# Patch embedding, latent-key attention and slot-routed expert-head attention for image batches

A Trainium2 kernel in raw Bass, and a series of changes to it. Each change is traced through the code, then its result is given.

The kernel embeds 17 tokens for each of 128 images, runs a first attention whose keys and values come from latents in `lat`, and then a second attention over padded (image, head) pairs. The second attention takes `NV` = 10 steps of 14 tiles in two halves `r`: PE forms the projections, scores and weighted sums in fixed PSUM banks, and ACT and DVE evacuate them, the projections as fp16 high and low parts. Pool duplicates the keys (`keys_twice`), splits the softmax weights (`split_weights`) and spreads them into block-diagonal matrices `bd`. SP, ACT and Pool issue the DMAs that store the pair results and gather them back. Each engine runs its own program, buffers alternate on `v % 2`, and explicit semaphore counts order every exchange.

## The inputs

The reference program's inputs, by name, type and shape:

~~~text
x: float32 [128, 3, 64, 64]
cls_tok: float32 [1, 1, 256]
L0_tok_W: float32 [256, 768]
L0_tok_b: float32 [256]
L0_tok_pos_emb: float32 [16, 256]
L0_attn_wq: float32 [256, 256]
L0_attn_wk_a: float32 [64, 256]
L0_attn_wk_b: float32 [256, 64]
L0_attn_wv_a: float32 [64, 256]
L0_attn_wv_b: float32 [256, 64]
L0_attn_wo: float32 [256, 256]
L0_ffn_Wq: float32 [256, 1024]
L0_ffn_bq: float32 [1024]
L0_ffn_Wk: float32 [256, 1024]
L0_ffn_bk: float32 [1024]
L0_ffn_Wv: float32 [256, 1024]
L0_ffn_bv: float32 [1024]
L0_ffn_Wr: float32 [256, 16]
L0_ffn_br: float32 [16]
L0_ffn_Wo: float32 [256, 256]
L0_ffn_bo: float32 [256]
~~~

## The kernel

This version passes the check below. Parts that the changes do not touch are left out, as marked.

~~~python
from contextlib import ExitStack
import concourse.bass as bass
from concourse import mybir
ALU = mybir.AluOpType
ACT = mybir.ActivationFunctionType
AX_X = mybir.AxisListType.X
F32 = mybir.dt.float32
F16 = mybir.dt.float16
I32 = mybir.dt.int32
P = 128
B = 128
D = 256
KT = D // P
NPATCH = 16
NTOK = NPATCH + 1
PDIM = 768
PKT = PDIM // P
NH1, HD1 = 16, 16
NE, HD2 = 16, 64
NSLOT = 4
EPS = 1e-5
BANK = 512
QROW = 32
IPG = P // QROW
NGRP = B // IPG
CHUNKS = [[0]] + [[4 * c + 1 + i for i in range(4)] for c in range(NPATCH // 4)]
UG = 2
UI = UG * IPG
NU = NGRP // UG
HH = NH1 // 2
ROWH = HH * NTOK
TP = IPG
NTILE = (B * NSLOT + NE * (TP - 1)) // TP
GR = 7
GU = 2 * GR
PU = GU * TP
NV = NTILE // GU
NPAIR = NTILE * TP
assert NV * GU == NTILE
TCOL = TP * NTOK
SLOTS = 3 * GR
WHEAD = 2 * KT * 192
PITCH = QROW * HD2
XS, WS = 16.0, 64.0
ROUND = 2.0 ** 23
CONSTS = {}
_at = 0
CST_FIRST = 0
for _name, _n in (("ident", P), ("own_head", HH), ("even", 1), ("odd", 1), ("eps", 1), ("eps_scaled", 1), ("cos", D), ("sin", D),
# ... lines 50 to 53 left out
    if _name == "sin":
        CST_FIRST = _at
NCONST = _at
def free(ap, *dims):
    return bass.AP(ap.tensor, ap.offset, [tuple(ap.ap[0])] + [tuple(d) for d in dims])
def flat(ap):
    return ap.rearrange("p a b -> p (a b)")
def build(nc, a, out, pair_rows):
    with ExitStack() as ctx:
        padded_rows = nc.dram_tensor("padded_rows", (NPAIR * QROW, HD2), F32, kind="Internal").ap()
        wsplit = nc.dram_tensor("wsplit", (NE, P, WHEAD), F16, kind="Internal").ap()
        def sb(name, cols, dt=F32):
            return ctx.enter_context(nc.sbuf_tensor(name, [P, cols], dt))
        def sem(name):
            return ctx.enter_context(nc.semaphore(name))
# ... lines 69 to 79 left out
        og2 = r1[:, 0:NTOK * D].rearrange("p (n d) -> p n d", n=NTOK)
        wst = r1[:, 0:4 * 1536].rearrange("p (s n) -> p s n", s=4)
        r2 = sb("r2", 6144)
        tokw = r2[:, 0:PKT * D].rearrange("p (k d) -> p k d", k=PKT)
        xn = r2[:, 1536:1536 + 8 * D].rearrange("p (r d) -> p r d", r=8)
        xnT = r2[:, 3584:3584 + 2 * KT * 512].rearrange("p (u k n) -> p u k n", u=2, k=KT)
        latk = r2[:, 5632:6144]
        v2 = r2[:, 0:1792].bitcast(F16).rearrange("p (u x g d) -> p u x g d", u=2, x=2, g=GU)
        o2 = r2[:, 1792:3584].rearrange("p (u g d) -> p u g d", u=2, g=GU)
        p2 = r2[:, 3584:4480].rearrange("p (u g q) -> p u g q", u=2, g=GU)
        p2T = r2[:, 4480:5376].rearrange("p (u g q) -> p u g q", u=2, g=GU)
        r3 = sb("r3", 2 * 2 * B * NTOK + B * QROW)
        qr = r3[:, 0:2 * B * NTOK].rearrange("p (f n) -> p f n", f=2)
        oT = qr
        kr = r3[:, 4352:8704].rearrange("p (f n) -> p f n", f=2)
        lat = r3[:, 8704:8704 + B * QROW]
        p1 = lat[:, 0:2048].rearrange("p (u b q) -> p u b q", u=2, b=32)
        p1T = lat[:, 2048:4096].rearrange("p (u b q) -> p u b q", u=2, b=32)
        _xg = 2 * KT * PU * QROW
        xg = r3[:, 0:_xg].bitcast(F16).rearrange("p (u k n) -> p u k n", u=2, k=2 * KT)
# ... lines 100 to 149 left out
        ps = ctx.enter_context(nc.psum_tensor("ps", [P, 8 * BANK], F32))
        def bank(i, lo=0, hi=BANK):
            return ps[:, i * BANK + lo:i * BANK + hi]
        def const(name):
            lo, hi = CONSTS[name]
            return cst[:, lo:hi]
# ... lines 156 to 164 left out
        b_split = sem("b_split")
        gap_clear = sem("gap_clear")
        bd_clear = sem("bd_clear")
        picked = sem("picked")
        bd_ready = sem("bd_ready")
        ps_clear = sem("ps_clear")
        lat_clear = sem("lat_clear")
# ... lines 172 to 182 left out
        rotated = sem("rotated")
        proj_in = sem("proj_in")
        proj_act = sem("proj_act")
        proj_dve = sem("proj_dve")
        lat_in = sem("lat_in")
        lat_ready = sem("lat_ready")
        latk_ready = sem("latk_ready")
        v_in = sem("v_in")
        v_act = sem("v_act")
        v_dve = sem("v_dve")
        kx0_ready = sem("kx0_ready")
        kx1_ready = sem("kx1_ready")
        s_done = sem("s_done")
# ... lines 196 to 268 left out
        def turned_pairs(c):
            return sum(-(-len(x) // 2) for x in CHUNKS[:c + 1])
        NPROJ = 4 * len(CHUNKS)
        HALF_PROJ = NPROJ // 2
        def pair_rows_of(v, j):
            return bass.AP(padded_rows.tensor, (v * PU + j) * PITCH, [(HD2, QROW), (IPG * PITCH, GU), (1, HD2)])
        LATE = 5 * 16
        FIRST_PART = 3
        def slot_of(t):
            return t % SLOTS
        def part_of(t):
            at, i = divmod(t, GR)
            return at % 3 * 2 + (i >= FIRST_PART)
        def landed(t):
            at, i = divmod(t, GR)
            return 16 * (at // 3 + 1) * (GR - FIRST_PART if i >= FIRST_PART else FIRST_PART)
        def fill_bank(at):
            return at % 4 if at < NFILL else at % 2
        def turn_bank(k, i):
            return i % 2 if k else i
        def turned_heads(k, i, x):
            lo, n = P * BATCHES[i][0], P * len(BATCHES[i])
            return ogT1[:, i % 2, x, 0:n] if k else ogT0[:, x, lo:lo + n]
        BATCHES = [list(range(n, min(n + 4, NTOK))) for n in range(0, NTOK, 4)]
        WO_BANKS = 6
        OG_FIRST = 4
        NFILL = 8
        FILL_ACT = [0, 2, 4, 6, 7]
        FILL_DVE = [1, 3, 5]
        def fill_tokens(f):
            return (NTOK // 2 + 1) * (f % 2), NTOK // 2 + 1 - f % 2
        block = ctx.enter_context(nc.Block())
        @block.sync
        def _(sp):
            def load(name, dst, src):
                sp.dma_start(dst, src).then_inc(ld[name], 16)
            load("cls", h[:, 0, :], a["cls"].partition_broadcast(P))
            load("tokw", tokw, a["tokw"])
            def patches(i):
                load(f"x0_{i}", xT[:, 0, :, P * i:P * i + P], a["x"][0, :, :, P * i:P * i + P])
# ... lines 309 to 353 left out
            def store_pairs(v, j):
                sp.dma_start(pair_rows_of(v, j), o2[QROW * j:QROW * j + QROW, v % 2])\
                    .then_inc(o2_stored[v % 2], 16)
            for v in range(NV):
                head = heads_of(v)
# ... lines 359 to 368 left out
            STORES = ((0, 4), (4, 8), (8, 12), (12, 15), (15, 17))
# ... lines 370 to 374 left out
        def _(pool):
            pool.memset(lat, 0.0).then_inc(lat_clear, 1)
            pool.memset(braw[:, :], 0.0).then_inc(b_clear, 1)
            pool.wait_ge(ld["tokb"], 16)
            pool.wait_ge(ld["pos0"], 16)
            def bias(n):
                pool.tensor_tensor(h[:, n, :], h[:, n, :], tokb[:, :], ALU.add).then_inc(hb_ready, 1)
# ... lines 382 to 419 left out
            def low_half(n):
                pool.wait_ge(xh_ready, n + 1)
                pool.tensor_tensor(xl[:, n, :], xs[:, n % 2, :], xh[:, n, :], ALU.subtract).then_inc(xl_ready, 1)
# ... lines 423 to 430 left out
            clear_gaps(0)
            pool.memset(free(q2[:, 0, 0, NTOK:], *gaps), 0.0).then_inc(gap_clear, 1)
            pool.memset(k2l32, 0.0).then_inc(gap_clear, 1)
            pool.memset(free(p2[:, 0, 0, NTOK:], (QROW, 2 * GU), (1, QROW - NTOK)), 0.0).then_inc(gap_clear, 1)
            for u in range(2):
                pool.memset(free(bd[:, u, 0, 0, NTOK:], *gaps), 0.0).then_inc(bd_clear, 1)
            clear_gaps(1)
            pool.wait_ge(ld["late"], LATE)
            def add_bias(n):
                pool.tensor_tensor(h[:, n, :], h[:, n, :], bo[:, :], ALU.add).then_inc(hbo_ready, 1)
            def biased(v):
                return min(NTOK, max(0, 2 * (v - 1)))
            def keys_twice(v, r):
                pool.wait_ge(k2_ready, 2 * v + r + 1)
                if v >= 2:
                    pool.wait_ge(s2_done, 2 * (v - 1))
                if r == 0 and v == 0:
                    pool.wait_ge(xg_clear, 4)
                    pool.wait_ge(bd_clear, 2)
                elif r == 1 and v >= 1:
                    pool.wait_ge(bd_ready, 4 * v)
                elif r == 0 and biased(v):
                    pool.wait_ge(hbo_ready, biased(v))
                else:
                    pool.wait_ge(k2_twice, 2 * v + r)
                lo, n = GR * TCOL * r, GR * TCOL
                pool.tensor_copy(k2[0:HD2, v % 2, lo:lo + n], k2[HD2:P, v % 2, lo:lo + n]).then_inc(k2_twice, 1)
            def split_weights(v):
                pool.wait_ge(p2T_ready, v + 1)
                used = lambda x: free(p2Tx[:, v % 2, x], (QROW, GU), (1, NTOK))
                full = free(p2T[:, v % 2], (QROW, GU), (1, NTOK))
                if v >= 2:
                    pool.wait_ge(bd_ready, 4 * (v - 1))
                pool.wait_ge(k2_twice, min(2 * v + 3, 2 * NV))
                pool.tensor_copy(used(0), full).then_inc(pT_high, 1)
                pool.wait_ge(pT_high, v + 1)
                pool.tensor_tensor(used(1), full, used(0), ALU.subtract).then_inc(pT_low, 1)
            def block_diagonal(v, r, x):
                if x:
                    pool.wait_ge(pT_low, v + 1)
                elif v >= 2:
                    pool.wait_ge(pv2_done, 2 * (v - 2) + r + 1)
                pool.tensor_tensor(free(bd[:, v % 2, x, GR * r, :], (P, GR), (QROW, IPG), (1, NTOK)),
                                   free(p2Tx[:, v % 2, x, GR * r], (QROW, GR), (0, IPG), (1, NTOK)),
                                   free(quad[:, :], (0, GR), (1, IPG), (0, NTOK)), ALU.mult).then_inc(bd_ready, 1)
            pool.wait_ge(made, 2)
            for v in range(NV + 1):
                if v < NV:
                    keys_twice(v, 0)
                if v >= 1:
                    split_weights(v - 1)
                    for r in range(2):
                        for x in range(2):
                            block_diagonal(v - 1, r, x)
                if v < NV:
                    keys_twice(v, 1)
                    if v >= 1:
                        pool.wait_ge(k2_twice, 2 * v + 2)
                    for n in range(biased(v), biased(v + 1)):
                        add_bias(n)
            for i in range(2):
                pool.wait_ge(o2_stored[i], len(range(i, NV, 2)) * IPG * 16)
            pool.wait_ge(idx_ready, 1)
            for s in range(NSLOT):
                pool.indirect_dma_start(og[:, s, :], None, padded_rows,
                                        bass.IndirectOffsetOnAxis(ap=idx[:, s:s + 1], axis=0))\
                    .then_inc(og_ready[s], 16)
        @block.scalar
        def _(act):
            def turned(c, k):
                i = (turned_pairs(c - 1) if c else 0) + k
                act.wait_ge(xn_turned, i + 1)
                if c >= 2:
                    act.wait_ge(proj_in, 4 * (c - 2) + 2)
                    act.wait_ge(lat_in, c - 1)
                n = min(2, len(CHUNKS[c]) - 2 * k) * P
                nc.scalar.activation(free(xnT[:, c % 2, 0, 2 * P * k:], (512, KT), (1, n)),
                                     free(bank(2 + k), (256, KT), (1, n)), ACT.Copy).then_inc(xnT_ready, 1)
            def project_out(r):
                act.wait_ge(proj_in, r + 1)
                chunk = CHUNKS[r // 4]
                nc.scalar.activation(free((qr if r % 4 < 2 else kr)[:, r % 2, chunk[0]:], (1, len(chunk)), (NTOK, B)),
                                     free(bank(4 + r % 4), (P, len(chunk)), (1, P)), ACT.Copy).then_inc(proj_act, 1)
            act.wait_ge(ld["cst"], 16)
            act.wait_ge(lat_clear, 1)
            def deviation(n):
                act.wait_ge(mv_ready, n + 1)
                nc.scalar.activation(sd[:, n:n + 1], mv[:, n, 1:2], ACT.Sqrt, bias=const("eps")).then_inc(sd_ready, 1)
            def latents_out(c):
                chunk = CHUNKS[c]
                act.wait_ge(lat_in, c + 1)
                for g in range(UG):
                    nc.scalar.activation(
                        free(lat[:, chunk[0] + P * g:], (1, len(chunk)), (QROW * UI, NU), (QROW, IPG)),
                        free(bank(2, g), (P, len(chunk)), (UI, NU), (UG, IPG)), ACT.Copy).then_inc(lat_ready, 1)
            def split_high(s):
                act.wait_ge(ld[f"w{s}"], 16)
# ... lines 528 to 530 left out
            deviation(0)
            for c in range(1, len(CHUNKS) + 1):
                positions = CHUNKS[c] if c < len(CHUNKS) else []
                for n in positions[:3]:
# ... lines 535 to 555 left out
            def v1_out(r):
                act.wait_ge(v_in, r + 1)
                nc.scalar.activation(free(v1[:, 2 * r, :], (1, BANK)), bank(4 + r % 4), ACT.Copy).then_inc(v_act, 1)
# ... lines 559 to 618 left out
            def fill_out(v, f):
                at = NFILL * v + f
                act.wait_ge(fill_done, at + 1)
                if v >= 2 and f == 0:
                    act.wait_ge(v2_in, 2 * (v - 1))
                    act.wait_ge(qk_done, 2 * (v - 1))
                first, n = fill_tokens(f)
                nc.scalar.activation(free(xg[:, v % 2, f // 2, first:], (QROW, PU), (1, n)),
                                     free(bank(fill_bank(at)), (1, PU), (PU, n)), ACT.Copy).then_inc(fill_act, 1)
            def q_out(v, r):
                act.wait_ge(qk_done, 2 * v + r + 1)
                if v < 2:
                    act.wait_ge(gap_clear, 1)
                else:
                    act.wait_ge(s2_done, 2 * (v - 1))
                    act.wait_ge(q2_low, 2 * (v - 1))
                nc.scalar.activation(free(q2[0:HD2, v % 2, GR * r, :], (P, GR), (QROW, IPG), (1, NTOK)),
                                     free(bank(2 + r)[0:HD2], (TCOL, GR), (NTOK, IPG), (1, NTOK)), ACT.Copy,
                                     scale=1 / (XS * WS)).then_inc(q2_ready, 1)
            def k_high(v, r):
                act.wait_ge(qk_done, 2 * v + r + 1)
                if v >= 2:
                    act.wait_ge(s2_done, 2 * (v - 1))
                    act.wait_ge(k2_twice, 2 * (v - 1))
                lo, n = GR * TCOL * r, GR * TCOL
                nc.scalar.activation(k2[HD2:P, v % 2, lo:lo + n], bank(2 + r, 0, n)[HD2:P], ACT.Copy,
                                     scale=1 / (XS * WS)).then_inc(k2_ready, 1)
            def v_out(v, r):
                act.wait_ge(v2_in, 2 * v + r + 1)
                if v >= 2:
                    act.wait_ge(pv2_done, 2 * (v - 1))
                    act.wait_ge(v2_low, 2 * (v - 1))
                nc.scalar.activation(free(v2[:, v % 2, 0, GR * r, :], (1, GR * HD2)), bank(4, 0, GR * HD2), ACT.Copy,
                                     scale=1 / (XS * WS)).then_inc(v2_ready, 1)
            def pick(v):
                act.wait_ge(s2_done, 2 * (v + 1))
                if v >= 2:
                    act.wait_ge(p2T_ready, v - 1)
                    act.wait_ge(rs2_ready, v - 1)
                for j in range(IPG):
                    rows = slice(QROW * j, QROW * j + QROW)
                    nc.scalar.activation(free(p2[rows, v % 2, 0, :], (GR * QROW, 2), (QROW, GR), (1, NTOK)),
                                         free(bank(5, NTOK * j)[rows], (BANK, 2), (TCOL, GR), (1, NTOK)),
                                         ACT.Copy).then_inc(picked, 1)
            def exponent(v):
                act.wait_ge(sub2_done, v + 1)
                nc.scalar.activation(p2[:, v % 2, :, 0:NTOK], p2[:, v % 2, :, 0:NTOK], ACT.Exp,
                                     scale=HD2 ** -0.5).then_inc(exp2_done, 1)
            for f in FILL_ACT:
                fill_out(0, f)
            for v in range(NV):
                def next_fill(f):
                    if v + 1 < NV:
                        fill_out(v + 1, f)
                if v >= 1:
                    pick(v - 1)
                q_out(v, 0)
                k_high(v, 0)
                next_fill(0)
                if v >= 1:
                    exponent(v - 1)
                v_out(v, 0)
                next_fill(2)
                q_out(v, 1)
                k_high(v, 1)
                next_fill(4)
                v_out(v, 1)
                next_fill(6)
                next_fill(7)
            pick(NV - 1)
            exponent(NV - 1)
            act.wait_ge(ld["late"], LATE)
            nc.scalar.activation(free(wo2x[:, 0, 0, :], (1, KT * D)), free(wo2[:, 0, :], (1, KT * D)), ACT.Copy,
                                 scale=WS).then_inc(wo2_high, 1)
            act.wait_ge(o2_ready, 2 * NV)
            for j in range(IPG // 2, IPG):
                act.dma_start(pair_rows_of(NV - 1, j), o2[QROW * j:QROW * j + QROW, (NV - 1) % 2])\
                    .then_inc(o2_stored[(NV - 1) % 2], 16)
            for k in range(KT):
                s = 2 * k + 1
# ... lines 699 to 703 left out
                for i, batch in enumerate(BATCHES):
                    e = len(BATCHES) * k + i
                    act.wait_ge(og_turned, e + 1)
                    if k == 1 and i >= 2:
                        act.wait_ge(wo2_done, BATCHES[i - 2][-1] + 1)
                    n = P * len(batch)
# ... lines 710 to 712 left out
        def _(dve):
# ... lines 714 to 731 left out
                                  ALU.subtract, ALU.mult).then_inc(xn_ready, 1)
            def project_out(r):
                dve.wait_ge(proj_in, r + 1)
                chunk = CHUNKS[r // 4]
                dve.tensor_copy(free((qr if r % 4 < 2 else kr)[:, r % 2, chunk[0]:], (1, len(chunk)), (NTOK, B)),
                                free(bank(4 + r % 4), (P, len(chunk)), (1, P))).then_inc(proj_dve, 1)
            def latents_out(c):
                dve.wait_ge(lat_ready, UG * (c + 1))
                if c >= 1:
                    dve.wait_ge(proj_in, 4 * c)
                chunk = CHUNKS[c]
                dve.tensor_copy(free(latk, (P, len(chunk)), (1, P)),
                                free(lat[:, chunk[0]:], (1, len(chunk)), (QROW, B))).then_inc(latk_ready, 1)
            def split_low(s):
                dve.wait_ge(w_high, s + 1)
                own = slice(NE // 2 * (s % 2), NE // 2 * (s % 2 + 1))
                dve.scalar_tensor_tensor(out=wring[:, own, s // 2, 1, :],
                                         in0=wst[:, s, :].rearrange("p (e d) -> p e d", e=NE // 2), scalar=WS,
                                         in1=wring[:, own, s // 2, 0, :], op0=ALU.mult, op1=ALU.subtract)\
                    .then_inc(w_low, 1)
# ... lines 752 to 754 left out
            for c in range(1, len(CHUNKS) + 1):
                if c < len(CHUNKS):
                    for n in CHUNKS[c]:
                        norm_stats(n)
                        if n != CHUNKS[c][0]:
                            norm_out(n - 1)
                        elif c >= 2:
                            project_out(4 * (c - 2) + 3)
                    norm_out(CHUNKS[c][-1])
                else:
                    project_out(4 * (c - 2) + 3)
                project_out(4 * (c - 1) + 1)
                latents_out(c - 1)
                if c == 3:
                    split_low(0)
                if c == 4:
                    split_low(1)
                    split_low(2)
            project_out(4 * (len(CHUNKS) - 1) + 3)
            split_low(3)
            dve.wait_ge(b_high, 1)
# ... lines 776 to 778 left out
            def v_out(r):
                dve.wait_ge(v_in, r + 1)
                dve.tensor_copy(free(v1[:, 2 * r, :], (1, BANK)), bank(4 + r % 4)).then_inc(v_dve, 1)
# ... lines 782 to 784 left out
            def scores(u):
                return free(bank(2 * (u % 2)), (BANK, 2), (NTOK, 16), (1, NTOK))
            def soft_in(u):
                dve.wait_ge(s_done, u + 1)
                dve.tensor_reduce(mx[:, u % 2, :], scores(u), AX_X, ALU.max).then_inc(mx_ready, 1)
                dve.wait_ge(mx_ready, u + 1)
                if u >= 2:
                    dve.wait_ge(p1T_ready, u - 1)
                dve.tensor_tensor(free(p1[:, u % 2], (512, 2), (32, 16), (1, NTOK)), scores(u),
                                  free(mx[:, u % 2, :], (16, 2), (1, 16), (0, NTOK)),
                                  ALU.subtract).then_inc(sub_done, 1)
            dve.wait_ge(v_in, NGRP // 4)
            for i in range(NU + 3):
# ... lines 798 to 804 left out
                if i < NU:
                    soft_in(i)
                if i == 0:
                    v_out(9)
# ... lines 809 to 836 left out
            def residual(n):
                dve.wait_ge(wo1_done, n + 1)
                dve.tensor_tensor(h[:, n, :], bank(n % 4, 0, D), h[:, n, :], ALU.add).then_inc(h2_ready, 1)
            def moments(n):
                dve.wait_ge(h2_ready, n + 1)
                dve.bn_stats(stats[:, NTOK + n, :], h[:, n, :]).then_inc(st2_ready, 1)
# ... lines 843 to 927 left out
            def one_hot(lo, hi):
                for s in range(NSLOT):
                    if s == 0:
                        step(dve.tensor_scalar(hot[:, lo:hi], const("pair")[:, lo:hi], at_slot[:, 0:1], None,
                                               ALU.is_equal))
                    else:
                        last = s == NSLOT - 1
                        ins = dve.scalar_tensor_tensor(
                            out=pairs_of[:, lo:hi] if last else hot[:, lo:hi], in0=const("pair")[:, lo:hi],
                            scalar=at_slot[:, s:s + 1], in1=hot[:, lo:hi], op0=ALU.is_equal, op1=ALU.add)
                        if last:
                            ins.then_inc(pairs_ready, 1)
                        else:
                            step(ins)
            one_hot(0, 2 * PU)
            def fill_out(v, f):
                at = NFILL * v + f
                dve.wait_ge(fill_done, at + 1)
                if v >= 2 and f == 1:
                    dve.wait_ge(v2_in, 2 * (v - 1))
                    dve.wait_ge(qk_done, 2 * (v - 1))
                first, n = fill_tokens(f)
                dve.tensor_copy(free(xg[:, v % 2, f // 2, first:], (QROW, PU), (1, n)),
                                free(bank(fill_bank(at)), (1, PU), (PU, n))).then_inc(fill_dve, 1)
            def low_halves(v, r):
                dve.wait_ge(q2_ready, 2 * v + r + 1)
                if v >= 2:
                    dve.wait_ge(s2_done, 2 * (v - 1))
                else:
                    dve.wait_ge(gap_clear, 2)
                lo, n = GR * TCOL * r, GR * TCOL
                rows = ((P, GR), (QROW, IPG), (1, NTOK))
                dve.scalar_tensor_tensor(
                    out=free(q2[HD2:P, v % 2, GR * r, :], *rows),
                    in0=free(bank(2 + r)[0:HD2], (TCOL, GR), (NTOK, IPG), (1, NTOK)), scalar=1 / (XS * WS),
                    in1=free(q2[0:HD2, v % 2, GR * r, :], *rows), op0=ALU.mult, op1=ALU.subtract).then_inc(q2_low, 1)
                dve.wait_ge(k2_ready, 2 * v + r + 1)
                dve.scalar_tensor_tensor(
                    out=k2l[0:HD2, v % 2, lo:lo + n], in0=bank(2 + r, 0, n)[HD2:P], scalar=1 / (XS * WS),
                    in1=k2[HD2:P, v % 2, lo:lo + n], op0=ALU.mult, op1=ALU.subtract).then_inc(k2_low, 1)
            def v_low(v, r):
                dve.wait_ge(v2_ready, 2 * v + r + 1)
                if v >= 2:
                    dve.wait_ge(pv2_done, 2 * (v - 1))
                dve.scalar_tensor_tensor(
                    out=free(v2[:, v % 2, 1, GR * r, :], (1, GR * HD2)), in0=bank(4, 0, GR * HD2),
                    scalar=1 / (XS * WS), in1=free(v2[:, v % 2, 0, GR * r, :], (1, GR * HD2)),
                    op0=ALU.mult, op1=ALU.subtract).then_inc(v2_low, 1)
            def soft_in(v):
                dve.wait_ge(picked, IPG * (v + 1))
                dve.tensor_reduce(mx[:, v % 2, 0:GU], p2[:, v % 2, :, 0:NTOK], AX_X, ALU.max).then_inc(mx2_ready, 1)
                dve.wait_ge(mx2_ready, v + 1)
                dve.tensor_tensor(p2[:, v % 2, :, 0:NTOK], p2[:, v % 2, :, 0:NTOK],
                                  free(mx[:, v % 2, :], (1, GU), (0, NTOK)), ALU.subtract).then_inc(sub2_done, 1)
            def soft_out(v):
                dve.wait_ge(exp2_done, v + 1)
                if v < 2:
                    dve.wait_ge(gap_clear, 3)
                if v >= 2:
                    dve.wait_ge(pT_low, v - 1)
                dve.transpose(free(p2T[:, v % 2], (1, GU * QROW)), free(p2[:, v % 2], (1, GU * QROW)))\
                    .then_inc(p2T_ready, 1)
                dve.tensor_reduce(rs[:, v % 2, 0:GU], p2[:, v % 2, :, 0:NTOK], AX_X, ALU.add).then_inc(rs2_ready, 1)
                dve.wait_ge(rs2_ready, v + 1)
                if v >= 2:
                    dve.wait_ge(o2_ready, 2 * (v - 1))
                dve.reciprocal(rinv[:, v % 2, 0:GU], rs[:, v % 2, 0:GU]).then_inc(rinv2_ready, 1)
            def head_out(v, r):
                dve.wait_ge(pv2_done, 2 * v + r + 1)
                dve.wait_ge(rinv2_ready, v + 1)
                if v >= 2:
                    dve.wait_ge(o2_stored[v % 2], v // 2 * IPG * 16)
                dve.tensor_tensor(o2[:, v % 2, GR * r:GR * r + GR, :], free(bank(7), (HD2, GR), (1, HD2)),
                                  free(rinv[:, v % 2, GR * r:], (1, GR), (0, HD2)), ALU.mult).then_inc(o2_ready, 1)
            for f in FILL_DVE:
                fill_out(0, f)
            for v in range(NV):
                def next_fill(f):
                    if v + 1 < NV:
                        fill_out(v + 1, f)
                if v >= 1:
                    soft_in(v - 1)
                low_halves(v, 0)
                next_fill(1)
                if v == 0:
                    one_hot(2 * PU, NPAIR)
                if v >= 1:
                    soft_out(v - 1)
                v_low(v, 0)
                next_fill(3)
                low_halves(v, 1)
                next_fill(5)
                v_low(v, 1)
                if v >= 1:
                    head_out(v - 1, 0)
                    head_out(v - 1, 1)
            soft_in(NV - 1)
            soft_out(NV - 1)
            head_out(NV - 1, 0)
            head_out(NV - 1, 1)
            dve.wait_ge(wo2_high, 1)
            dve.scalar_tensor_tensor(out=free(wo2x[:, 1, 0, :], (1, KT * D)), in0=free(wo2[:, 0, :], (1, KT * D)),
                                     scalar=WS, in1=free(wo2x[:, 0, 0, :], (1, KT * D)), op0=ALU.mult,
                                     op1=ALU.subtract).then_inc(wo2_split, 1)
# ... lines 1032 to 1058 left out
        def _(pe):
# ... lines 1060 to 1068 left out
            def turn(c, k):
                pe.wait_ge(xn_ready, CHUNKS[c][min(2 * k + 1, len(CHUNKS[c]) - 1)] + 1)
                if c >= 1 and k == 0:
                    pe.wait_ge(lat_ready, UG * c)
                if c >= 2 and k == 1:
                    pe.wait_ge(xnT_ready, turned_pairs(c - 1))
                for i, n in enumerate(CHUNKS[c][2 * k:2 * k + 2]):
                    for t in range(KT):
                        mm = pe.transpose(bank(2 + k, 256 * t + P * i, 256 * t + P * i + P),
                                          xn[:, n % 8, P * t:P * t + P], ident)
                mm.then_inc(xn_turned, 1)
            def project(r, moving, weights, kts):
                if r >= 4:
                    pe.wait_ge(proj_dve if r % 2 else proj_act, (r - 4) // 2 + 1)
                n = P * len(CHUNKS[r // 4])
                for k in range(kts):
                    mm = pe.matmul(bank(4 + r % 4, 0, n), weights(k)[:, P * (r % 2):P * (r % 2) + P], moving(k),
                                   start=k == 0, stop=k == kts - 1)
                mm.then_inc(proj_in, 1)
            def q_and_latents(c):
                n = P * len(CHUNKS[c])
                pe.wait_ge(xnT_ready, turned_pairs(c))
                if c == 0:
                    pe.wait_ge(rotated, 2)
                tokens = lambda k: xnT[:, c % 2, k, 0:n]
                project(4 * c, tokens, lambda k: wq[:, k, 0, :], KT)
                project(4 * c + 1, tokens, lambda k: wq[:, k, 0, :], KT)
                if c == 0:
                    pe.wait_ge(ld["wlat"], 16)
                for k in range(KT):
                    mm = pe.matmul(bank(2, 0, n), wlat[:, k, :], tokens(k), start=k == 0, stop=k == KT - 1)
                mm.then_inc(lat_in, 1)
            def keys(c):
                if c == 0:
                    pe.wait_ge(rotated, 3)
                pe.wait_ge(latk_ready, c + 1)
                latents = lambda k: latk[:, 0:P * len(CHUNKS[c])]
                project(4 * c + 2, latents, lambda k: wk[:, 0, :], 1)
                project(4 * c + 3, latents, lambda k: wk[:, 0, :], 1)
            def keep_awake(times):
                for i in range(times):
                    pe.matmul(bank(3), ident16[:, :], free(ident16[:, :], (0, 4), (1, P)), start=True, stop=True)
            pe.wait_ge(ps_clear, 1)
            pe.wait_ge(ld["tokw"], 16)
            for c in range(1, len(CHUNKS) + 1):
                positions = CHUNKS[c] if c < len(CHUNKS) else []
                for n in positions[:3]:
                    embed(n)
                    if n == positions[0] and c >= 2:
                        keys(c - 2)
                if c == 1:
                    pe.wait_ge(ld["cst"], 16)
                for k in range(-(-len(CHUNKS[c - 1]) // 2)):
                    turn(c - 1, k)
                for n in positions[3:]:
# ... lines 1124 to 1126 left out
                q_and_latents(c - 1)
            keys(len(CHUNKS) - 1)
            def scores(u):
                pe.wait_ge(kx0_ready, u + 1)
                pe.wait_ge(kx1_ready, HH * (u + 1))
                if u >= 2:
                    pe.wait_ge(sub_done, u - 1)
                for f in range(2):
                    for i in range(UI):
                        j, at = QROW * (i % IPG), i // IPG * ROWH
                        img = UI * u + UG * (i % IPG) + i // IPG
                        mm = pe.matmul(bank(2 * (u % 2) + f, at, at + ROWH)[j:j + NTOK],
                                       qr[:, f, NTOK * img:NTOK * img + NTOK],
                                       kx[:, u % 2, f, ROWH * i:ROWH * i + ROWH], start=True, stop=True)
                mm.then_inc(s_done, 1)
            def weigh(u):
# ... lines 1143 to 1145 left out
                for turn, j in enumerate((0, 2, 1, 3)):
                    rows = slice(QROW * j, QROW * j + NTOK)
                    if turn >= 2:
                        pe.wait_ge(pv_done, IPG * u + turn - 1)
                    for g in range(UG):
                        for f in range(2):
                            at = 2 * P * (j % 2) + P * g + 2 * NTOK * f
                            for c in range(4):
                                b = 16 * f + HH * g + 2 * c
                                lo = P * f + QROW * c
                                mm = pe.matmul(bank(4 + 2 * (u % 2) + j // 2, at, at + 2 * NTOK)[QROW * c:QROW * c + QROW],
                                               v1[rows, UG * u + g, lo:lo + QROW],
                                               p1T[rows, u % 2, b:b + 2, 0:NTOK], start=True, stop=True)
                    mm.then_inc(pv_done, 1)
            pe.wait_ge(ld["late"], LATE)
            pe.wait_ge(lat_ready, UG * len(CHUNKS))
            for r in range(NGRP // 2):
                if r == 8:
                    scores(0)
                if r == 12:
                    scores(1)
                if r < 4:
# ... lines 1168 to 1170 left out
                for i in range(2):
                    g = 2 * r + i
                    mm = pe.matmul(bank(4 + r % 4, D * i, D * i + D), lat[:, P * g:P * g + P], wv[:, :],
                                   start=True, stop=True)
                mm.then_inc(v_in, 1)
# ... lines 1176 to 1184 left out
            def sum_tokens(n):
                pe.wait_ge(xl_ready, n + 1)
                for k in range(KT):
                    for x in (xh, xl):
                        mm = pe.matmul(bank(4 + k, 0, P), x[:, n, P * k:P * k + P], ident16[:, :],
                                       start=n == 0 and x is xh, stop=n == NTOK - 1 and x is xl)
                return mm
            SUM_LAG = 5
# ... lines 1193 to 1236 left out
            def gathered(v):
                pe.wait_ge(fill_act, len(FILL_ACT) * (v + 1))
                pe.wait_ge(fill_dve, len(FILL_DVE) * (v + 1))
            TERMS = [(k, w, x) for k in range(KT) for w, x in ((0, 0), (1, 0), (0, 1))]
            def qk(v, r):
                at = 2 * v + r
                if at >= 2:
                    pe.wait_ge(q2_low, at - 1)
                    pe.wait_ge(k2_low, at - 1)
                for i in range(GR):
                    t = GR * at + i
                    if i in (0, FIRST_PART):
                        pe.wait_ge(head_in[part_of(t)], landed(t))
                    dst = bank(2 + r, TCOL * i, TCOL * i + TCOL)
                    pe.matmul(dst, wb[:, 0:P], free(tile_head[:, t:t + 1], (0, TCOL)), start=True, stop=False)
                    for m, (k, w, x) in enumerate(TERMS):
                        mm = pe.matmul(dst, wring[:, slot_of(t), k, w, 0:P],
                                       free(xg[:, v % 2, KT * x + k, P * (t % GU):], (QROW, TP), (1, NTOK)),
                                       start=False, stop=m == len(TERMS) - 1)
                mm.then_inc(qk_done, 1)
            def v_of(v, r):
                at = 2 * v + r
                if v < 2:
                    pe.wait_ge(xg_clear, 2 * (v + 1))
                if at >= 1:
                    pe.wait_ge(v2_low, at)
                for i in range(GR):
                    t = GR * at + i
                    g = t % GU
                    dst = bank(4, HD2 * i, HD2 * i + HD2)
                    pe.matmul(dst, free(tile_head[:, t:t + 1], (0, P)), wb[:, P:], start=True, stop=False)
                    for m, (k, w, x) in enumerate(TERMS):
                        mm = pe.matmul(dst, xg[:, v % 2, KT * x + k, P * g:P * g + P],
                                       wring[:, slot_of(t), k, w, P:], start=False, stop=m == len(TERMS) - 1)
                mm.then_inc(v2_in, 1)
            def scores2(v, r):
                pe.wait_ge(q2_low, 2 * v + r + 1)
                pe.wait_ge(k2_low, 2 * v + r + 1)
                pe.wait_ge(k2_twice, 2 * v + r + 1)
                if v == 0:
                    pe.wait_ge(gap_clear, 2)
                if v >= 1:
                    pe.wait_ge(picked, IPG * v)
                for i in range(GR):
                    g = GR * r + i
                    dst = bank(5 + r, TCOL * i, TCOL * i + TCOL)
                    pe.matmul(dst, q2[:, v % 2, g, :], k2[:, v % 2, TCOL * g:TCOL * g + TCOL], start=True, stop=False)
                    mm = pe.matmul(dst, q2[:, v % 2, g, :], k2l[:, v % 2, TCOL * g:TCOL * g + TCOL],
                                   start=False, stop=True)
                mm.then_inc(s2_done, 1)
            def weigh2(v, r):
                pe.wait_ge(bd_ready, 4 * v + 2 * r + 2)
                if v < 2:
                    pe.wait_ge(bd_clear, 2)
                pe.wait_ge(v2_low, 2 * v + r + 1)
                if 2 * v + r >= 1:
                    pe.wait_ge(o2_ready, 2 * v + r)
                for i in range(GR):
                    g = GR * r + i
                    for m, (b, x) in enumerate(((0, 0), (0, 1), (1, 0))):
                        mm = pe.matmul(bank(7, HD2 * i, HD2 * i + HD2), bd[:, v % 2, b, g, :], v2[:, v % 2, x, g, :],
                                       start=m == 0, stop=m == 2)
                mm.then_inc(pv2_done, 1)
            keep_awake(0)
            pe.wait_ge(b_split, 1)
            pe.wait_ge(pairs_ready, 1)
            for f in range(NFILL):
                gather(0, f)
            for v in range(NV):
                def next_fills(*fs):
                    for f in fs:
                        if v + 1 < NV:
                            gather(v + 1, f)
                gathered(v)
                qk(v, 0)
                next_fills(0, 1)
                v_of(v, 0)
                next_fills(2, 3)
                qk(v, 1)
                next_fills(4)
                scores2(v, 0)
                next_fills(5)
                v_of(v, 1)
                next_fills(6, 7)
                if v >= 1:
                    weigh2(v - 1, 0)
                scores2(v, 1)
                if v >= 1:
                    weigh2(v - 1, 1)
            weigh2(NV - 1, 0)
            weigh2(NV - 1, 1)
            pe.wait_ge(ld["late"], LATE)
            def turn_heads(k, i):
                e = len(BATCHES) * k + i
                pe.wait_ge(og2_dve, 2 * (k + 1) - (i == 0))
                pe.wait_ge(og2_act, 2 * (k + 1) - (i == 0))
                if k == 1:
                    pe.wait_ge(ogT_ready, i + 1 if i < 2 else e - 1)
                for at, n in enumerate(BATCHES[i]):
                    mm = pe.transpose(bank(turn_bank(k, i), P * at, P * at + P), og2[:, n, P * k:P * k + P], ident)
                mm.then_inc(og_turned, 1)
            for i in range(2):
                pe.wait_ge(o2_stored[i], len(range(i, NV, 2)) * IPG * 16)
            keep_awake(24)
            pe.wait_ge(wo2_split, 1)
            for i in range(len(BATCHES)):
                turn_heads(0, i)
            turn_heads(1, 0)
            for i, batch in enumerate(BATCHES):
                if i + 1 < len(BATCHES):
# ... lines 1347 to 1359 left out
    def put(name, value):
        lo, hi = CONSTS[name]
        tab[:, lo:hi] = value
# ... lines 1363 to 1382 left out
def kernel(**inputs):
# ... lines 1384 to 1388 left out
    def tiled(w):
        return np.ascontiguousarray(w.reshape(-1, P, w.shape[1]).transpose(1, 0, 2))
# ... lines 1391 to 1420 left out
    aps = {n: nc.dram_tensor(f"in_{n}", v.shape, mb.dt.from_np(v.dtype), kind="ExternalInput").ap()
           for n, v in arrays.items()}
    out = nc.dram_tensor("out", (B, NTOK, D), F32, kind="ExternalOutput").ap()
    pair_rows = nc.dram_tensor("pair_rows", (NPAIR, NTOK * HD2), F32, kind="Internal").ap()
# ... lines 1425 to 1428 left out
~~~

## The check

Each version is built for the chip and then run in the instruction-level simulator with its race detector on. The run must end, and the outputs must be finite and agree with the reference within bounds. A version can fail by a data race (a PSUM bank conflict among them), a semaphore race, a deadlock, NaN or inf, wrong values, a read of memory that it has not written, or a refusal by the build. The simulator fills memory that was never written with NaN and refuses most reads of bytes that still belong to an earlier tile.

## Change 1, to the kernel above

~~~diff
--- before.py
+++ after.py
@@ -83,7 +83,6 @@
         tokw = r2[:, 0:PKT * D].rearrange("p (k d) -> p k d", k=PKT)
         xn = r2[:, 1536:1536 + 8 * D].rearrange("p (r d) -> p r d", r=8)
         xnT = r2[:, 3584:3584 + 2 * KT * 512].rearrange("p (u k n) -> p u k n", u=2, k=KT)
-        latk = r2[:, 5632:6144]
         v2 = r2[:, 0:1792].bitcast(F16).rearrange("p (u x g d) -> p u x g d", u=2, x=2, g=GU)
         o2 = r2[:, 1792:3584].rearrange("p (u g d) -> p u g d", u=2, g=GU)
         p2 = r2[:, 3584:4480].rearrange("p (u g q) -> p u g q", u=2, g=GU)
@@ -186,7 +185,6 @@
         proj_dve = sem("proj_dve")
         lat_in = sem("lat_in")
         lat_ready = sem("lat_ready")
-        latk_ready = sem("latk_ready")
         v_in = sem("v_in")
         v_act = sem("v_act")
         v_dve = sem("v_dve")
@@ -735,13 +733,6 @@
                 chunk = CHUNKS[r // 4]
                 dve.tensor_copy(free((qr if r % 4 < 2 else kr)[:, r % 2, chunk[0]:], (1, len(chunk)), (NTOK, B)),
                                 free(bank(4 + r % 4), (P, len(chunk)), (1, P))).then_inc(proj_dve, 1)
-            def latents_out(c):
-                dve.wait_ge(lat_ready, UG * (c + 1))
-                if c >= 1:
-                    dve.wait_ge(proj_in, 4 * c)
-                chunk = CHUNKS[c]
-                dve.tensor_copy(free(latk, (P, len(chunk)), (1, P)),
-                                free(lat[:, chunk[0]:], (1, len(chunk)), (QROW, B))).then_inc(latk_ready, 1)
             def split_low(s):
                 dve.wait_ge(w_high, s + 1)
                 own = slice(NE // 2 * (s % 2), NE // 2 * (s % 2 + 1))
@@ -764,7 +755,6 @@
                 else:
                     project_out(4 * (c - 2) + 3)
                 project_out(4 * (c - 1) + 1)
-                latents_out(c - 1)
                 if c == 3:
                     split_low(0)
                 if c == 4:
@@ -1101,8 +1091,8 @@
             def keys(c):
                 if c == 0:
                     pe.wait_ge(rotated, 3)
-                pe.wait_ge(latk_ready, c + 1)
-                latents = lambda k: latk[:, 0:P * len(CHUNKS[c])]
+                pe.wait_ge(lat_ready, UG * (c + 1))
+                latents = lambda k: free(lat[:, CHUNKS[c][0]:], (1, len(CHUNKS[c])), (QROW, B))
                 project(4 * c + 2, latents, lambda k: wk[:, 0, :], 1)
                 project(4 * c + 3, latents, lambda k: wk[:, 0, :], 1)
             def keep_awake(times):
@@ -1158,7 +1148,6 @@
                                                p1T[rows, u % 2, b:b + 2, 0:NTOK], start=True, stop=True)
                     mm.then_inc(pv_done, 1)
             pe.wait_ge(ld["late"], LATE)
-            pe.wait_ge(lat_ready, UG * len(CHUNKS))
             for r in range(NGRP // 2):
                 if r == 8:
                     scores(0)
~~~

The change drops the `latk` copy, its semaphore and DVE's `latents_out`, makes `keys` read `lat` through a strided view after waiting on `lat_ready`, and removes PE's later `lat_ready` wait. Two things are to be checked: whether `lat_ready` at `UG * (c + 1)` covers every element `keys(c)` reads, and whether all `lat` writes stay ordered before the `v1` matmuls and the reuse as `p1` and `p1T`.

ACT's `latents_out(c)` issues one activation per `g in range(UG)`, each with `.then_inc(lat_ready, 1)`. With `UI` 8 and `NU` 16, each writes 16 × 4 = 64 image slots, and the offset `P * g` selects the other four slots of every eight. ACT is a strict FIFO, so `UG * (c + 1)` means that both activations of chunks 0 to `c` are done, which is all 128 slots. `keys(c)` reads exactly those columns, `(1, len(CHUNKS[c])), (QROW, B)`. Later chunks write other columns. The count covers the read.

`keys(len(CHUNKS) - 1)` waits for 2 × 5 = 10, the value of the deleted wait, and precedes the `v1` matmuls in PE's program, so `lat` is complete before them. DVE's `soft_in` follows `dve.wait_ge(v_in, NGRP // 4)`, a count of 8. The Trainium skill's page "TensorE: Matmul & The Clock Gate" states that matmuls complete in program order. At 8, every read by `keys` is therefore over, before `p1` is written and before the loop turns `p1` into `p1T`. The reuse stays ordered.

Verdict: it passes the check.

Result: the version passed the check.

## Change 2, on top of change 1

~~~diff
--- before.py
+++ after.py
@@ -944,7 +944,7 @@
                 if v >= 2:
                     dve.wait_ge(s2_done, 2 * (v - 1))
                 else:
-                    dve.wait_ge(gap_clear, 2)
+                    dve.wait_ge(gap_clear, 1)
                 lo, n = GR * TCOL * r, GR * TCOL
                 rows = ((P, GR), (QROW, IPG), (1, NTOK))
                 dve.scalar_tensor_tensor(
~~~

The change lowers the `gap_clear` count that DVE's `low_halves` awaits for `v < 2` from 2 to 1. Two things are to be checked: whether Pool's memset of `k2l32` is ordered before the first `low_halves` writes to `k2l`, and whether Pool's memset of the `q2` gaps is ordered before the `low_halves` writes to `q2`.

Pool raises `gap_clear` three times, in this order: after the memset of the `q2` gaps, of `k2l32`, and of the `p2` gaps. `low_halves(0, 0)` now proceeds at 1. Its second `scalar_tensor_tensor` writes `k2l[0:HD2, 0, 0:476]` after `q2_ready` and `k2_ready` reach 1. Those come from ACT's `q_out(0, 0)`, which asks for `gap_clear` at 1, and `k_high(0, 0)`, which asks for `qk_done` at 1 from PE's `qk(0, 0)`. None of these waits needs the second memset. PE's own wait for 2 stands in `scores2`, behind `k2_low`, so it follows the DVE write. The memset of `k2l32` and this write of `k2l` are unordered, and zeros landing second would erase the low halves.

The `q2` memset is the first of the three. Each Q7 core takes its instructions in FIFO order, and an instruction completes when all eight cores have finished, so a count of 1 means that memset is done. The write to `q2` is ordered. The race is the pair of writes to `k2l`.

Verdict: it fails with a data race.

Result: the version failed with a data race.

~~~text
RaceCondition: Single-core race (core 0)
WRITE(r3) without proper synchronization with prior op WRITE(r3) which is Pool instruction #85, but this WRITE is only synchronized with Pool instructions through #84.
Prior Instruction I-1299 :  PL Memset out=[dt.float32@r3_set+9912:[[12800, 128], [1, 952]]] mode=Const constant=0  update:S[gap_clear]++1
Current Instruction I-3239 : DVE TensorScalarPtr wait:S[k2_ready]>=1 out=[dt.float16@r3_set+19824:[[25600, 64], [1, 476]]] in=[dt.float32@ps_set+263168:[[4096, 64], [1, 476]], 0.0009765625, dt.float16@r3_set+1656320:[[25600, 64], [1, 476]]] op0=AluOpType.mult reverse0=False op1=AluOpType.subtract reverse1=False apply_transpose=False is_tensor_scalar_addr=False is_scalar_tensor_tensor=True is_tensor_tensor_scan=False negate_second_output=False  update:S[k2_low]++1
~~~

## Change 3, to the kernel above

~~~diff
--- before.py
+++ after.py
@@ -444,13 +444,15 @@
                 pool.wait_ge(k2_ready, 2 * v + r + 1)
                 if v >= 2:
                     pool.wait_ge(s2_done, 2 * (v - 1))
-                if r == 0 and v == 0:
+                if v == 0 and r == 0:
                     pool.wait_ge(xg_clear, 4)
                     pool.wait_ge(bd_clear, 2)
-                elif r == 1 and v >= 1:
-                    pool.wait_ge(bd_ready, 4 * v)
                 elif r == 0 and biased(v):
                     pool.wait_ge(hbo_ready, biased(v))
+                elif r == 0 and v >= 2:
+                    pool.wait_ge(bd_ready, 4 * (v - 2) + 2)
+                elif r == 1 and v >= 2:
+                    pool.wait_ge(bd_ready, 4 * (v - 1))
                 else:
                     pool.wait_ge(k2_twice, 2 * v + r)
                 lo, n = GR * TCOL * r, GR * TCOL
@@ -461,7 +463,7 @@
                 full = free(p2T[:, v % 2], (QROW, GU), (1, NTOK))
                 if v >= 2:
                     pool.wait_ge(bd_ready, 4 * (v - 1))
-                pool.wait_ge(k2_twice, min(2 * v + 3, 2 * NV))
+                pool.wait_ge(k2_twice, min(2 * v + 4, 2 * NV))
                 pool.tensor_copy(used(0), full).then_inc(pT_high, 1)
                 pool.wait_ge(pT_high, v + 1)
                 pool.tensor_tensor(used(1), full, used(0), ALU.subtract).then_inc(pT_low, 1)
@@ -474,20 +476,23 @@
                                    free(p2Tx[:, v % 2, x, GR * r], (QROW, GR), (0, IPG), (1, NTOK)),
                                    free(quad[:, :], (0, GR), (1, IPG), (0, NTOK)), ALU.mult).then_inc(bd_ready, 1)
             pool.wait_ge(made, 2)
-            for v in range(NV + 1):
-                if v < NV:
-                    keys_twice(v, 0)
+            def block_diagonals(v, r):
+                for x in range(2):
+                    block_diagonal(v, r, x)
+            for v in range(NV):
+                keys_twice(v, 0)
+                if v >= 2:
+                    block_diagonals(v - 2, 1)
+                keys_twice(v, 1)
                 if v >= 1:
                     split_weights(v - 1)
-                    for r in range(2):
-                        for x in range(2):
-                            block_diagonal(v - 1, r, x)
-                if v < NV:
-                    keys_twice(v, 1)
-                    if v >= 1:
-                        pool.wait_ge(k2_twice, 2 * v + 2)
-                    for n in range(biased(v), biased(v + 1)):
-                        add_bias(n)
+                    block_diagonals(v - 1, 0)
+                for n in range(biased(v), biased(v + 1)):
+                    add_bias(n)
+            block_diagonals(NV - 2, 1)
+            split_weights(NV - 1)
+            block_diagonals(NV - 1, 0)
+            block_diagonals(NV - 1, 1)
             for i in range(2):
                 pool.wait_ge(o2_stored[i], len(range(i, NV, 2)) * IPG * 16)
             pool.wait_ge(idx_ready, 1)
@@ -670,15 +675,15 @@
                 def next_fill(f):
                     if v + 1 < NV:
                         fill_out(v + 1, f)
-                if v >= 1:
-                    pick(v - 1)
                 q_out(v, 0)
                 k_high(v, 0)
                 next_fill(0)
                 if v >= 1:
-                    exponent(v - 1)
+                    pick(v - 1)
                 v_out(v, 0)
                 next_fill(2)
+                if v >= 1:
+                    exponent(v - 1)
                 q_out(v, 1)
                 k_high(v, 1)
                 next_fill(4)
@@ -1005,23 +1010,25 @@
                 def next_fill(f):
                     if v + 1 < NV:
                         fill_out(v + 1, f)
-                if v >= 1:
-                    soft_in(v - 1)
                 low_halves(v, 0)
                 next_fill(1)
                 if v == 0:
                     one_hot(2 * PU, NPAIR)
+                if v >= 2:
+                    head_out(v - 2, 1)
+                v_low(v, 0)
                 if v >= 1:
-                    soft_out(v - 1)
-                v_low(v, 0)
+                    soft_in(v - 1)
                 next_fill(3)
                 low_halves(v, 1)
                 next_fill(5)
+                if v >= 1:
+                    soft_out(v - 1)
                 v_low(v, 1)
                 if v >= 1:
                     head_out(v - 1, 0)
-                    head_out(v - 1, 1)
             soft_in(NV - 1)
+            head_out(NV - 2, 1)
             soft_out(NV - 1)
             head_out(NV - 1, 0)
             head_out(NV - 1, 1)
@@ -1310,6 +1317,10 @@
                 gathered(v)
                 qk(v, 0)
                 next_fills(0, 1)
+                if v >= 1:
+                    scores2(v - 1, 1)
+                if v >= 2:
+                    weigh2(v - 2, 1)
                 v_of(v, 0)
                 next_fills(2, 3)
                 qk(v, 1)
@@ -1320,9 +1331,8 @@
                 next_fills(6, 7)
                 if v >= 1:
                     weigh2(v - 1, 0)
-                scores2(v, 1)
-                if v >= 1:
-                    weigh2(v - 1, 1)
+            scores2(NV - 1, 1)
+            weigh2(NV - 2, 1)
             weigh2(NV - 1, 0)
             weigh2(NV - 1, 1)
             pe.wait_ge(ld["late"], LATE)
~~~

The change re-pipelines the second attention across Pool, ACT, DVE and PE, moving `scores2(v - 1, 1)` and `weigh2(v - 2, 1)` behind `qk(v, 0)` and adjusting waits. Two things are to be checked: whether every wait in the new orders is met by work not queued behind it, and whether `p2Tx`, `bd` and `rinv` are overwritten only after their last readers under the new `bd_ready` counts.

PE issues `qk(v, 0)` ahead of `weigh2(v - 2, 1)`, whose `bd_ready` count `4 * (v - 1)` needs Pool's `keys_twice(v, 0)` first, and that needs `k_high(v, 0)` and counts that earlier iterations raise. `weigh2(v - 1, 0)` needs `keys_twice(v, 1)`, fed by `qk(v, 1)`, also issued earlier. `pick(v - 1)` needs `scores2(v - 1, 1)`, which follows `qk(v, 0)`. The waits are reachable.

Products and `weigh2` calls still run in the order of `(v, r)`. So `bd_ready` at `4 * (v - 1)` covers the last readers of `p2Tx`, and `pv2_done` at `2 * (v - 2) + r + 1` those of `bd`. `soft_out` takes `o2_ready` at `2 * (v - 1)` before rewriting `rinv`. These hold.

What decides is Pool against itself. At `v` 2, `keys_twice(2, 0)` waits for `hbo_ready` at 2 and copies `k2[HD2:P]` to `k2[0:HD2]`. Next comes `block_diagonal(0, 1, 0)`, which has no wait, since `x` is 0 and `v` is below 2. Pool's cores are not held in step: core 0 can still read partitions 64–79 of `k2` while core 4 reads them of `p2Tx`, which is unsafe on trn2. This is a race.

Verdict: it fails with a data race.

Result: the version failed with a data race.

~~~text
RaceCondition: Serialization hazard (Pool instruction with Q7 core 0 reading SBUF partitions 64-79 then Pool instruction with Q7 core 4 reading SBUF partitions 64-79): the earlier instruction is Pool instruction #101 and engine Pool is only synchronized with Pool instructions through #100 when the current instruction issues; two Q7 cores both reading, or both writing, the same 16 SBUF partitions at the same time can corrupt data and hang the Pool engine (seen on trn2 hardware). Make the Pool engine wait for the earlier instruction's completion before it issues the current one.
Earlier instruction:
I-1333 :  PL TensorCopy wait:S[hbo_ready]>=2 out=[dt.float16@r3_set+17920:[[25600, 64], [1, 476]]] in=[dt.float16@r3_set+1656320:[[25600, 64], [1, 476]]]  update:S[k2_twice]++1
Current instruction:
[cut]
~~~

## Change 4, to the kernel above

~~~diff
--- before.py
+++ after.py
@@ -444,13 +444,15 @@
                 pool.wait_ge(k2_ready, 2 * v + r + 1)
                 if v >= 2:
                     pool.wait_ge(s2_done, 2 * (v - 1))
-                if r == 0 and v == 0:
+                if v == 0 and r == 0:
                     pool.wait_ge(xg_clear, 4)
                     pool.wait_ge(bd_clear, 2)
-                elif r == 1 and v >= 1:
-                    pool.wait_ge(bd_ready, 4 * v)
                 elif r == 0 and biased(v):
                     pool.wait_ge(hbo_ready, biased(v))
+                elif r == 0 and v >= 2:
+                    pool.wait_ge(bd_ready, 4 * (v - 2) + 2)
+                elif r == 1 and v >= 2:
+                    pool.wait_ge(bd_ready, 4 * (v - 1))
                 else:
                     pool.wait_ge(k2_twice, 2 * v + r)
                 lo, n = GR * TCOL * r, GR * TCOL
@@ -461,7 +463,7 @@
                 full = free(p2T[:, v % 2], (QROW, GU), (1, NTOK))
                 if v >= 2:
                     pool.wait_ge(bd_ready, 4 * (v - 1))
-                pool.wait_ge(k2_twice, min(2 * v + 3, 2 * NV))
+                pool.wait_ge(k2_twice, min(2 * v + 4, 2 * NV))
                 pool.tensor_copy(used(0), full).then_inc(pT_high, 1)
                 pool.wait_ge(pT_high, v + 1)
                 pool.tensor_tensor(used(1), full, used(0), ALU.subtract).then_inc(pT_low, 1)
@@ -474,20 +476,25 @@
                                    free(p2Tx[:, v % 2, x, GR * r], (QROW, GR), (0, IPG), (1, NTOK)),
                                    free(quad[:, :], (0, GR), (1, IPG), (0, NTOK)), ALU.mult).then_inc(bd_ready, 1)
             pool.wait_ge(made, 2)
-            for v in range(NV + 1):
-                if v < NV:
-                    keys_twice(v, 0)
+            def block_diagonals(v, r):
+                if r == 1:
+                    pool.wait_ge(k2_twice, min(2 * v + 5, 2 * NV))
+                for x in range(2):
+                    block_diagonal(v, r, x)
+            for v in range(NV):
+                keys_twice(v, 0)
+                if v >= 2:
+                    block_diagonals(v - 2, 1)
+                keys_twice(v, 1)
                 if v >= 1:
                     split_weights(v - 1)
-                    for r in range(2):
-                        for x in range(2):
-                            block_diagonal(v - 1, r, x)
-                if v < NV:
-                    keys_twice(v, 1)
-                    if v >= 1:
-                        pool.wait_ge(k2_twice, 2 * v + 2)
-                    for n in range(biased(v), biased(v + 1)):
-                        add_bias(n)
+                    block_diagonals(v - 1, 0)
+                for n in range(biased(v), biased(v + 1)):
+                    add_bias(n)
+            block_diagonals(NV - 2, 1)
+            split_weights(NV - 1)
+            block_diagonals(NV - 1, 0)
+            block_diagonals(NV - 1, 1)
             for i in range(2):
                 pool.wait_ge(o2_stored[i], len(range(i, NV, 2)) * IPG * 16)
             pool.wait_ge(idx_ready, 1)
@@ -670,15 +677,15 @@
                 def next_fill(f):
                     if v + 1 < NV:
                         fill_out(v + 1, f)
-                if v >= 1:
-                    pick(v - 1)
                 q_out(v, 0)
                 k_high(v, 0)
                 next_fill(0)
                 if v >= 1:
-                    exponent(v - 1)
+                    pick(v - 1)
                 v_out(v, 0)
                 next_fill(2)
+                if v >= 1:
+                    exponent(v - 1)
                 q_out(v, 1)
                 k_high(v, 1)
                 next_fill(4)
@@ -1005,23 +1012,25 @@
                 def next_fill(f):
                     if v + 1 < NV:
                         fill_out(v + 1, f)
-                if v >= 1:
-                    soft_in(v - 1)
                 low_halves(v, 0)
                 next_fill(1)
                 if v == 0:
                     one_hot(2 * PU, NPAIR)
+                if v >= 2:
+                    head_out(v - 2, 1)
+                v_low(v, 0)
                 if v >= 1:
-                    soft_out(v - 1)
-                v_low(v, 0)
+                    soft_in(v - 1)
                 next_fill(3)
                 low_halves(v, 1)
                 next_fill(5)
+                if v >= 1:
+                    soft_out(v - 1)
                 v_low(v, 1)
                 if v >= 1:
                     head_out(v - 1, 0)
-                    head_out(v - 1, 1)
             soft_in(NV - 1)
+            head_out(NV - 2, 1)
             soft_out(NV - 1)
             head_out(NV - 1, 0)
             head_out(NV - 1, 1)
~~~

The change reorders the second attention on Pool, ACT and DVE, splitting the block-diagonal work into `block_diagonals` with a new `k2_twice` wait, while PE's order stays. Two things are to be checked: whether the `bd_ready` count `weigh2(v - 1, 1)` awaits is reachable from work PE has already issued, and whether `p2Tx` and `bd` are overwritten only after their last readers.

PE's order at `v` 1 ends with `weigh2(0, 0)`, `scores2(1, 1)` and `weigh2(0, 1)`. The last waits for `bd_ready` at 4 × 0 + 2 + 2 = 4. Of the products, Pool's iteration 1 now issues only `block_diagonals(0, 0)`, which brings `bd_ready` to 2 and lets `weigh2(0, 0)` pass. The other two products, `block_diagonals(0, 1)`, come in iteration 2, behind `keys_twice(2, 0)`.

That copy waits for `k2_ready` at 5, raised by ACT's `k_high(2, 0)`. ACT stands ahead of it at `q_out(2, 0)`, which waits for `qk_done` at 5. PE has finished four `qk` calls, and the fifth, `qk(2, 0)`, is queued behind `weigh2(0, 1)`. PE waits for Pool with 2 of 4, Pool for ACT with 4 of 5, and ACT for PE with 4 of 5. The circle is closed.

At the second place, `split_weights(v)` takes `bd_ready` at `4 * (v - 1)` and `block_diagonal` takes `pv2_done` at `2 * (v - 2) + r + 1`. Products and `weigh2` calls keep `(v, r)` order, so these cover the last readers. The kernel deadlocks.

Verdict: it deadlocks.

Result: the version deadlocked.

~~~text
DeadlockException: Deadlock detected!
simulate(): machine quiescent with 5 timeline(s) still parked — deadlock:
  Core 0: ACT waits for PE, PE waits for PL, PL waits for ACT.
  Core 0: ACT is stuck at I-2105 (EventSemaphore, just before kernel.py:642): qk_done (Sem205) is 4 and must be >= 5. PE I-6398 (Matmult, kernel.py:1262) would add 1, but comes 73 instructions after I-6321, where PE is stuck; 15 more instructions would add to it.
  Core 0: PE is stuck at I-6321 (EventSemaphore, just before kernel.py:1306): bd_ready (Sem137) is 2 and must be >= 4. PL I-1335 (TensorTensor, kernel.py:475) would add 1, but comes 2 instructions after I-1332, where PL is stuck; 37 more instructions would add to it.
[cut]
~~~

## Change 5, on top of change 1

~~~diff
--- before.py
+++ after.py
@@ -1286,7 +1286,6 @@
                         mm = pe.matmul(bank(7, HD2 * i, HD2 * i + HD2), bd[:, v % 2, b, g, :], v2[:, v % 2, x, g, :],
                                        start=m == 0, stop=m == 2)
                 mm.then_inc(pv2_done, 1)
-            keep_awake(0)
             pe.wait_ge(b_split, 1)
             pe.wait_ge(pairs_ready, 1)
             for f in range(NFILL):
@@ -1324,9 +1323,6 @@
                 for at, n in enumerate(BATCHES[i]):
                     mm = pe.transpose(bank(turn_bank(k, i), P * at, P * at + P), og2[:, n, P * k:P * k + P], ident)
                 mm.then_inc(og_turned, 1)
-            for i in range(2):
-                pe.wait_ge(o2_stored[i], len(range(i, NV, 2)) * IPG * 16)
-            keep_awake(24)
             pe.wait_ge(wo2_split, 1)
             for i in range(len(BATCHES)):
                 turn_heads(0, i)
~~~

The change removes two `keep_awake` calls and PE's waits on `o2_stored` before `turn_heads`. Two things are to be checked: whether the remaining waits order the `turn_heads` transposes after the last readers of the PSUM banks they write, and whether `og2_dve` and `og2_act` alone guarantee that PE reads `og2` after the gathered heads are complete.

`turn_heads(0, i)` writes banks 0 to 4, one per batch. `fill_act` at 50 and `fill_dve` at 30, awaited in `gathered(9)`, close every fill evacuation, including the last ones of banks 0 and 1. Banks 2 and 3 are read by `q_out`, `k_high` and `low_halves`. `scores2(9, 1)` waits for `q2_low` and `k2_low` at 20, and `low_halves` itself follows `q2_ready` and `k2_ready`. Bank 4 is read by `v_out` and `v_low`, and `weigh2(9, 1)` waits for `v2_low` at 20. All these waits precede `turn_heads` in PE's program. `turn_heads(1, i)` keeps its `ogT_ready` wait for banks 0 and 1. `keep_awake(0)` issues nothing, and `keep_awake(24)` only wrote bank 3. The banks are free.

The deleted waits asked for 5 × 4 × 16 = 320 on each `o2_stored`, which counts stores into `padded_rows`. Pool waits for those same counts before it issues `indirect_dma_start` into `og`. They therefore precede the gather and could not order a read of `og2`. That ordering rests on `og2_dve` and `og2_act` in `turn_heads`, which stay. Nothing needed is lost.

Verdict: it passes the check.

Result: the version passed the check.

## Change 6, on top of change 1

~~~diff
--- before.py
+++ after.py
@@ -1262,8 +1262,6 @@
                 pe.wait_ge(q2_low, 2 * v + r + 1)
                 pe.wait_ge(k2_low, 2 * v + r + 1)
                 pe.wait_ge(k2_twice, 2 * v + r + 1)
-                if v == 0:
-                    pe.wait_ge(gap_clear, 2)
                 if v >= 1:
                     pe.wait_ge(picked, IPG * v)
                 for i in range(GR):
~~~

The change removes PE's wait for `gap_clear` at 2 from `scores2` at `v == 0`. Two things are to be checked: whether the waits on `q2_low` and `k2_low` order the zeroed gaps of `q2` before the first `scores2` matmul, and whether they order the memset of `k2l32` before PE reads the parts of `k2l` that `low_halves` does not write.

Pool raises `gap_clear` first after the memset of the `q2` gaps and second after that of `k2l32`. Every Q7 core takes its instructions in FIFO order and an instruction completes when all eight cores have finished, so a count of 2 means both memsets are done. DVE's `low_halves(v, r)` has `dve.wait_ge(gap_clear, 2)` for `v < 2`, ahead of both of its `scalar_tensor_tensor` instructions. The first of these carries `.then_inc(q2_low, 1)`. `scores2(0, 0)` reads the whole of `q2[:, 0, g, :]`, gaps included, after `q2_low` reaches 1. That increment exists only after `gap_clear` was 2, so the zeroed gaps come first.

`low_halves` writes `k2l[0:HD2]`, while the matmul takes all 128 partitions of `k2l`. Partitions 64 to 127 hold the zeros of the `k2l32` memset. `scores2(0, 0)` waits for `k2_low` at 1, raised by the second DVE instruction, which also stands behind `gap_clear` at 2. The memset thus precedes the read through DVE. `scores2(0, 1)` and all later calls follow on PE's queue, so the deleted wait ordered nothing further.

Verdict: it passes the check.

Result: the version passed the check.
